# Reordering and re-synchronising the TensorE and VectorE accesses to PSUM bank 7 in the cross-attention pipeline

A Trainium2 kernel in raw Bass, reviewed for correctness before it was run.

## The reference

~~~python
import numpy as np
import jax
import jax.numpy as jnp
def _softmax(x, axis=-1):
    return jax.nn.softmax(x, axis=axis)
def _gelu(x):
    return jax.nn.gelu(x, approximate=True)
def _silu(x):
    return jax.nn.silu(x)
def _sigmoid(x):
    return jax.nn.sigmoid(x)
def _layernorm(x, axis=-1, eps=1e-05):
    m = jnp.mean(x, axis=axis, keepdims=True)
    v = jnp.var(x, axis=axis, keepdims=True)
    return (x - m) / jnp.sqrt(v + eps)
def _scatter_add(tgt, idx, src, axis=0):
    return tgt.at[idx].add(src)
def _segment_sum(src, seg, n):
    return jax.ops.segment_sum(src, seg, n)
kernel_name = 'mk_perceiver_d1_seqx_r2_b8b0c0'
def setup_inputs(seed: int=0):
    np.random.seed(seed)
    _w = jnp.asarray
    def _rec_inputs():
        import jax
        import jax.numpy as jnp
        _rk = jax.random.key(seed)
        x = 7.22e-05 + 1 * jax.random.normal(jax.random.fold_in(_rk, 1), (32, 32, 512), jnp.float32)
        _lenS = 32 - jax.random.randint(jax.random.fold_in(_rk, 7), (32,), 0, max(1, 32 // 4) + 1, jnp.int32)
        _lenS2 = 257 - jax.random.randint(jax.random.fold_in(_rk, 8), (32,), 0, max(1, 257 // 4) + 1, jnp.int32)
        _ctx_1024P = jax.random.normal(jax.random.fold_in(_rk, 11), (32, 16, 512), jnp.float32)
        _ctx_1024c = jax.random.dirichlet(jax.random.fold_in(_rk, 511), 0.3 * jnp.ones((16,), jnp.float32), (32, 257))
        _ctx_1024t = jnp.einsum('bsk,bkd->bsd', _ctx_1024c, _ctx_1024P)
        _ctx_1024t = _ctx_1024t * jax.lax.rsqrt(jnp.mean(jnp.square(_ctx_1024t)) + 1e-12) * 0.953939
        ctx_1024 = 4.13588e-05 + 0.999923 * (_ctx_1024t + 0.3 * jax.random.normal(jax.random.fold_in(_rk, 611), (32, 257, 512), jnp.float32))
        return (x, ctx_1024)
    x, ctx_1024 = _rec_inputs()
    def _L0_xattn_setup():
        import jax, jax.numpy as jnp
        import numpy as np
        NUM_HEADS = 16
        def _split_heads(x):
            B, S, D = x.shape
            return x.reshape(B, S, NUM_HEADS, D // NUM_HEADS).transpose(0, 2, 1, 3)
        key = jax.random.key(seed)
        kq, kk, kv = jax.random.split(key, 3)
        B, S, D = (4, 1024, 512)
        return {'queries': jax.random.normal(kq, (B, S, D), dtype=jnp.float32), 'keys': jax.random.normal(kk, (B, S, D), dtype=jnp.float32), 'values': jax.random.normal(kv, (B, S, D), dtype=jnp.float32)}
    _L0_xattn_all = _L0_xattn_setup()
    _L0_xattn_in = {k: v for k, v in _L0_xattn_all.items() if k in ()}
    del _L0_xattn_all
    def _L0_attn_setup():
        import jax, jax.numpy as jnp
        import numpy as np
        NUM_HEADS = 16
        PAD_ID = 0.0
        key = jax.random.key(seed)
        ks = jax.random.split(key, 9)
        B, T, C = (2, 1024, 512)
        x = jax.random.normal(ks[0], (B, T, C), dtype=jnp.float32)
        lim = (6.0 / (C + C)) ** 0.5
        def w(k):
            return jax.random.uniform(k, (C, C), dtype=jnp.float32, minval=-lim, maxval=lim)
        def b(k):
            return jax.random.uniform(k, (C,), dtype=jnp.float32)
        return {'x': x, 'wq_w': w(ks[1]), 'wq_b': b(ks[2]), 'wk_w': w(ks[3]), 'wk_b': b(ks[4]), 'wv_w': w(ks[5]), 'wv_b': b(ks[6]), 'wo_w': w(ks[7]), 'wo_b': b(ks[8])}
    _L0_attn_all = _L0_attn_setup()
    _L0_attn_in = {k: v for k, v in _L0_attn_all.items() if k in ('wq_w', 'wq_b', 'wk_w', 'wk_b', 'wv_w', 'wv_b', 'wo_w', 'wo_b')}
    del _L0_attn_all
    def _L0_ffn_setup():
        import jax, jax.numpy as jnp
        import numpy as np
        TOPK = 8
        NUM_EXPERTS = 64
        FFN = 1536
        CAPACITY = 160
        def _swiglu(x, w1, w2):
            h = x @ w1.T
            x1, x2 = jnp.split(h, 2, axis=-1)
            return x1 * jax.nn.silu(x2) @ w2.T
        key = jax.random.key(seed)
        ks = jax.random.split(key, 6)
        B, S, H = (1, 256, 512)
        scale = 0.02
        return {'hidden_states': jax.random.normal(ks[0], (B, S, H), jnp.float32), 'wg': jax.random.normal(ks[1], (NUM_EXPERTS, H), jnp.float32) * scale, 'shared_w1': jax.random.normal(ks[2], (2 * FFN, H), jnp.float32) * scale, 'shared_w2': jax.random.normal(ks[3], (H, FFN), jnp.float32) * scale, 'expert_w1': jax.random.normal(ks[4], (NUM_EXPERTS, 2 * FFN, H), jnp.float32) * scale, 'expert_w2': jax.random.normal(ks[5], (NUM_EXPERTS, H, FFN), jnp.float32) * scale}
    _L0_ffn_all = _L0_ffn_setup()
    _L0_ffn_in = {k: v for k, v in _L0_ffn_all.items() if k in ('wg', 'shared_w1', 'shared_w2', 'expert_w1', 'expert_w2')}
    del _L0_ffn_all
    return {'x': x, 'ctx_1024': ctx_1024, 'L0_attn_wq_w': _L0_attn_in['wq_w'], 'L0_attn_wq_b': _L0_attn_in['wq_b'], 'L0_attn_wk_w': _L0_attn_in['wk_w'], 'L0_attn_wk_b': _L0_attn_in['wk_b'], 'L0_attn_wv_w': _L0_attn_in['wv_w'], 'L0_attn_wv_b': _L0_attn_in['wv_b'], 'L0_attn_wo_w': _L0_attn_in['wo_w'], 'L0_attn_wo_b': _L0_attn_in['wo_b'], 'L0_ffn_wg': _L0_ffn_in['wg'], 'L0_ffn_shared_w1': _L0_ffn_in['shared_w1'], 'L0_ffn_shared_w2': _L0_ffn_in['shared_w2'], 'L0_ffn_expert_w1': _L0_ffn_in['expert_w1'], 'L0_ffn_expert_w2': _L0_ffn_in['expert_w2']}
def reference(x, ctx_1024, L0_attn_wq_w, L0_attn_wq_b, L0_attn_wk_w, L0_attn_wk_b, L0_attn_wv_w, L0_attn_wv_b, L0_attn_wo_w, L0_attn_wo_b, L0_ffn_wg, L0_ffn_shared_w1, L0_ffn_shared_w2, L0_ffn_expert_w1, L0_ffn_expert_w2):
    import jax
    import jax.numpy as jnp
    def _L0_xattn_ref(queries, keys, values):
        import jax, jax.numpy as jnp
        import numpy as np
        NUM_HEADS = 16
        def _split_heads(x):
            B, S, D = x.shape
            return x.reshape(B, S, NUM_HEADS, D // NUM_HEADS).transpose(0, 2, 1, 3)
        q = _split_heads(queries)
        k = _split_heads(keys)
        v = _split_heads(values)
        d_k = k.shape[-1]
        scale = 1.0 / jnp.sqrt(jnp.asarray(d_k, dtype=q.dtype))
        scores = jnp.einsum('bhqd,bhkd->bhqk', q, k) * scale
        weights = jax.nn.softmax(scores, axis=-1)
        out = jnp.einsum('bhqk,bhkd->bhqd', weights, v)
        B, H, S, Dh = out.shape
        return out.transpose(0, 2, 1, 3).reshape(B, S, H * Dh)
    def _L0_attn_ref(x, wq_w, wq_b, wk_w, wk_b, wv_w, wv_b, wo_w, wo_b):
        import jax, jax.numpy as jnp
        import numpy as np
        NUM_HEADS = 16
        PAD_ID = 0.0
        B, T, C = x.shape
        H = NUM_HEADS
        Dh = C // H
        scale = Dh ** (-0.5)
        q = (x @ wq_w.T + wq_b).reshape(B, T, H, Dh)
        k = (x @ wk_w.T + wk_b).reshape(B, T, H, Dh)
        v = (x @ wv_w.T + wv_b).reshape(B, T, H, Dh)
        scores = jnp.einsum('bthd,bshd->bhts', q, k) * scale
        key_mask = (x[:, :, 0] != PAD_ID)[:, None, None, :]
        scores = jnp.where(key_mask, scores, -jnp.inf)
        attn = jax.nn.softmax(scores, axis=-1)
        out = jnp.einsum('bhts,bshd->bthd', attn, v).reshape(B, T, C)
        return out @ wo_w.T + wo_b
    def _L0_ffn_ref(hidden_states, wg, shared_w1, shared_w2, expert_w1, expert_w2):
        import jax, jax.numpy as jnp
        import numpy as np
        TOPK = 8
        NUM_EXPERTS = 64
        FFN = 1536
        CAPACITY = 160
        def _swiglu(x, w1, w2):
            h = x @ w1.T
            x1, x2 = jnp.split(h, 2, axis=-1)
            return x1 * jax.nn.silu(x2) @ w2.T
        B, S, H = hidden_states.shape
        T = B * S
        x = hidden_states.reshape(T, H)
        shared_out = _swiglu(x, shared_w1, shared_w2)
        logits = x.astype(jnp.float32) @ wg.T
        gates = jax.nn.softmax(logits, axis=-1)
        w_topk, idx_topk = jax.lax.top_k(gates, TOPK)
        denom = jnp.maximum(w_topk.sum(-1, keepdims=True), jnp.finfo(jnp.float32).eps)
        w_topk = w_topk / denom
        A = T * TOPK
        flat_e = idx_topk.reshape(A)
        flat_w = w_topk.reshape(A)
        flat_t = jnp.repeat(jnp.arange(T), TOPK)
        order = jnp.argsort(flat_e)
        se, st, sw = (flat_e[order], flat_t[order], flat_w[order])
        counts = jnp.zeros(NUM_EXPERTS, jnp.int32).at[flat_e].add(1)
        starts = jnp.cumsum(counts) - counts
        rank = jnp.arange(A) - starts[se]
        valid = rank < CAPACITY
        buf = jnp.zeros((NUM_EXPERTS, CAPACITY, H), x.dtype).at[se, rank].set(x[st], mode='drop')
        h = jnp.einsum('ech,efh->ecf', buf, expert_w1)
        x1, x2 = jnp.split(h, 2, axis=-1)
        out = jnp.einsum('ecf,ehf->ech', x1 * jax.nn.silu(x2), expert_w2)
        y = out[se, jnp.clip(rank, 0, CAPACITY - 1)]
        y = jnp.where(valid[:, None], y * sw[:, None].astype(y.dtype), 0.0)
        combined = jnp.zeros((T, H), x.dtype).at[st].add(y)
        return (shared_out + combined).reshape(B, S, H)
    x = x + _L0_xattn_ref(_layernorm(x, axis=-1), ctx_1024, ctx_1024)
    x = x + _L0_attn_ref(_layernorm(x, axis=-1), L0_attn_wq_w, L0_attn_wq_b, L0_attn_wk_w, L0_attn_wk_b, L0_attn_wv_w, L0_attn_wv_b, L0_attn_wo_w, L0_attn_wo_b)
    x = x + _L0_ffn_ref(_layernorm(x, axis=-1), L0_ffn_wg, L0_ffn_shared_w1, L0_ffn_shared_w2, L0_ffn_expert_w1, L0_ffn_expert_w2)
    return x
_drawn_inputs = setup_inputs
def setup_inputs(seed=0):
    import zlib
    import numpy as np
    out = dict(_drawn_inputs(seed))
    spreads = {}
    factors = {'L0_attn_wk_b': 8.0,
     'L0_ffn_wg': 3.093,
     'L0_ffn_expert_w1': 2.722,
     'L0_ffn_expert_w2': 2.721}
    for name, (base, spread) in spreads.items():
        noise = np.random.default_rng([zlib.crc32(name.encode()), seed]).standard_normal(out[name].shape)
        drawn = base * np.exp(spread * noise) if base else spread * noise
        out[name] = jnp.asarray(drawn.astype(out[name].dtype))
    for name, factor in factors.items():
        out[name] = (out[name] * factor).astype(out[name].dtype)
    return out
~~~

## The kernel before

This version failed with a data race:

~~~text
PsumBankConflict: PSUM bank conflict (core 0): DVE READ(ps) and the earlier PE WRITE(ps) both use PSUM bank 7, partitions 32-63, and nothing orders them: the earlier instruction is PE instruction #138 and engine DVE is only synchronized with PE instructions through #129. Two engines may not access one 2048-byte PSUM bank within the same 32-partition quadrant at the same time, reads included and whether or not their bytes overlap (here partitions 32-63 on PE and 0-127 on DVE): the bank is one single-ported RAM per partition and the hardware does not arbitrate. On trn2 the NEFF runs to completion and NRT reports TRAINIUM_NC_ERROR_TYPE_PSUM_COLLISION (NRT_EXEC_COMPLETED_WITH_ERR, code 1004), a colliding read can return corrupted data and a colliding Activation or DVE write is mostly dropped; measured for every pairing of a PE write, an Activation read or write and a DVE read or write in one block, clean across quadrants and across banks. Order the two with a semaphore wait, or put them on different banks. (neuron-cc's scheduler fences such pairs, in a pass concourse does not run; Tile serializes the accesses to each PSUM bank.)
Prior Instruction I-585 :  PE Matmult wait:S[a_spread_done]>=2 out=[dt.float32@ps_set+134912:[[4096, 32], [1, 32]]] in=[dt.float32@a_PL_set+32:[[64, 128], [1, 32]], dt.float32@a_fold_set:[[32, 128], [1, 32]]] start_tensor_calc=True stop_tensor_calc=True tile_size=(128, 32) tile_position=(0, 32)  update:S[a_sel_done]++1
[cut]
~~~

Parts that the change does not touch are left out, as marked.

~~~python
from contextlib import ExitStack
import concourse.bass as bass
from concourse import mybir
F32 = mybir.dt.float32
F32R = mybir.dt.float32r
BF16 = mybir.dt.bfloat16
I32 = mybir.dt.int32
ALU = mybir.AluOpType
ACT = mybir.ActivationFunctionType
AX = mybir.AxisListType
P = 128
B = 32
SQ = 32
SK = 257
D = 512
G = D // P
DH = 32
T = B * SQ
TT = T // P
NE = 64
TOPK = 8
FFN = 1536
J = FFN // P
CAP = 160
CAP2 = CAP - P
UP = 2 * G * P
CW = UP + D
PAIRS = J // 2
LAG = 3
H = 16
HALF = T // 2
SCALE = float(DH) ** -0.5
EPS = 1e-5
FEPS = 1.1920928955078125e-07
MASKED = -(2.0 ** 126)
NB = FFN // D
NP = NE * NB
UNIT = G * D
LOW = 3
RING = 8
MORE = 2
HELD = 5
R = RING + MORE
SLOTS = tuple((LOW + 2 + i) % RING for i in range(RING)) + tuple(range(RING, R))
PAIR = 2 * CW
NH = CAP // 32
# ... lines 47 to 66 left out
def layernorm(dve, X, XN, mv, small, done, std_ready, xn_ready, first=0, end=TT):
    var, r, a = small[:, 0, :], small[:, 1, :], small[:, 2, :]
    done.then(dve.tensor_scalar(var, mv[:, :, 1], EPS, None, ALU.add))
    dve.wait_ge(std_ready, 1)
    done.then(dve.reciprocal(r, r))
# ... lines 72 to 91 left out
def program(nc, x, ctx_k, ctx_v, ctx_l, wq, wk, wv, wo, bq, bk, bv, bo, wg, shared, experts, out):
    root = ExitStack()
    with root:
        def allocator(stack):
            def sb(name, shape, dt=F32):
                return stack.enter_context(nc.sbuf_tensor(name, shape, dt))
            return sb
        def sem(name):
            return root.enter_context(nc.semaphore(name))
        sb = allocator(root)
        ps = root.enter_context(nc.psum_tensor("ps", [P, 8, 512], F32))
        xn_dram = nc.dram_tensor("xn_scratch", [T, D], F32, kind="Internal").ap()
        X = sb("X", [P, TT, D])
# ... lines 105 to 116 left out
        W = sb("W", [P, 4, G, D])
# ... lines 118 to 120 left out
        with ExitStack() as st:
            sb = allocator(st)
            XN = sb("a_XN", [P, TT, D])
            XT = sb("a_XT", [P, G, T])
            K = sb("a_K", [P, 4, G, SK])
            V = sb("a_V", [P, 4, 2, D])
            PR = sb("a_PR", [P, 3, G, SK + 1])
            PT = sb("a_PT", [P, 2, 2, G, P])
            AT = sb("a_AT", [P, 2, 2 * G, P])
            VL = sb("a_VL", [P, 2, D])
            LK = sb("a_LK", [P, D])
            OT = sb("a_OT", [P, D])
            place = sb("a_place", [P, G, 4, 2])
            PL = sb("a_PL", [P, 2, G, 4, 2])
# ... lines 135 to 159 left out
            pt_ready = sem("a_pt_ready")
            pv_done = sem("a_pv_done")
            at_ready = sem("a_at_ready")
            sel_done = sem("a_sel_done")
            rs_ready = sem("a_rs_ready")
            lw_ready = sem("a_lw_ready")
            lk_ready = sem("a_lk_ready")
            last_added = sem("a_last_added")
            back_psum = sem("a_back_psum")
            back_taken = sem("a_back_taken")
            x1_ready = sem("a_x1_ready")
            LV = 3
            def tile_ending(b, lag):
                return (b - lag) // 4 if b >= lag + 3 and (b - lag) % 4 == 3 and (b - lag) // 4 < TT else None
            def sums(t):
                return ps[:, 7, 256 + 32 * (t % 2):288 + 32 * (t % 2)].rearrange("p (c v) -> p c v", v=2)
            def halved(v, half):
                return v.rearrange("p (c w d) -> p c w d", w=2, d=DH)[:, :, half, :]
            block = st.enter_context(nc.Block())
            @block.sync
            def _(sp):
                for i in range(4):
                    sp.dma_start(X[:, 2 * i:2 * i + 2, :], x_dram[:, 2 * i:2 * i + 2, :]).then_inc(x_in[i], 16)
                def keys(b):
                    if b >= 4:
                        sp.wait_ge(s_done, 2 * (b - 3))
                    sp.dma_start(K[:, b % 4, :, :], ctx_k[b]).then_inc(k_in[b % 4], 16)
                def context(b):
                    if b >= 4:
                        sp.wait_ge(pv_done, b - 3)
                    sp.dma_start(V[:, b % 4, :, :], ctx_v[b]).then_inc(v_in[b % 4], 16)
                def last_row(b):
                    if b >= 8 and b % 4 == 0:
                        sp.wait_ge(lk_ready, b // 4 - 1)
                    sp.dma_start(VL[SQ * (b % 4):SQ * (b % 4) + SQ, b // 4 % 2, :], ctx_l[b:b + 1, :].to_broadcast([SQ, D])).then_inc(vl_in[b // 4 % 2], 16)
                for b in range(4):
                    keys(b)
                    context(b)
                for b in range(B):
                    if b + 4 < B:
                        keys(b + 4)
                    if b >= 4:
                        context(b)
                    last_row(b)
                for i, w in enumerate((wq, wk, wv, wo)):
                    sp.dma_start(W[:, i, :, :], w).then_inc(w_in, 16)
                for i, v in enumerate((bq, bk)):
                    sp.dma_start(bqk[:, i, :], v).then_inc(w_in, 16)
                for i, v in enumerate((bv, bo)):
                    sp.dma_start(bvo[:, i, :], v.to_broadcast([P, D])).then_inc(w_in, 16)
            @block.gpsimd
            def _(pool):
                pool.memset(ident[:, :], 0.0).then_inc(made, 1)
                pool.memset(place[:, :, :, :], 0.0).then_inc(made, 1)
                pool.wait_ge(made, 2)
                pool.affine_select(out=ident[:, :], in_=ident[:, :], compare_op=ALU.not_equal, fill=1.0, base=0,
                                   pattern=[[-1, P]], channel_multiplier=1).then_inc(ident_ready, 1)
                pool.wait_ge(ident_ready, 1)
                for n in range(4 * G):
                    g, h = n // 4, n % 4
                    c = h ^ g
                    if n >= 1:
                        pool.wait_ge(made, 2 + n)
                    pool.memset(place[32 * c:32 * c + 32, g, h, :], 1.0).then_inc(made, 1)
                def spread(b):
                    pool.wait_ge(exp_done, 4 * b + 4)
                    if b >= 2:
                        pool.wait_ge(sel_done, b - 1)
                    pool.tensor_tensor(PL[:, b % 2, :, :, :],
                                       PR[:, b % 3, :, SK - 1:SK + 1].rearrange("p g (o v) -> p g o v", o=1).to_broadcast([P, G, 4, 2]),
                                       place[:, :, :, :], ALU.mult).then_inc(spread_done, 1)
                def add_last(t):
                    pool.wait_ge(lw_ready, t + 1)
                    pool.wait_ge(vl_in[t % 2], 64 * (t // 2 + 1))
                    if t >= 1:
                        pool.wait_ge(last_added, t)
                    pool.tensor_tensor(LK[:, :].rearrange("p (c d) -> p c d", c=H), VL[:, t % 2, :].rearrange("p (c d) -> p c d", c=H),
                                       lw[:, t % 2, :].rearrange("p (c o) -> p c o", o=1).to_broadcast([P, H, DH]),
                                       ALU.mult).then_inc(lk_ready, 1)
                    pool.wait_ge(lk_ready, t + 1)
                    pool.tensor_tensor(X[:, t, :], X[:, t, :], LK[:, :], ALU.add).then_inc(last_added, 1)
                pool.wait_ge(made, 2 + 4 * G)
                for b in range(B + 5):
                    if 1 <= b <= B:
                        spread(b - 1)
                    t = tile_ending(b, 3)
                    if t is not None:
                        add_last(t)
            @block.tensor
            def _(pe):
                pe.wait_ge(ident_ready, 1)
                transpose_tiles(pe, ps, XN, ident, xn_ready, xt_psum, xt_copied)
                pe.wait_ge(xt_copied, TT)
                def scores(b):
                    i = b % 4
                    pe.wait_ge(k_in[i], 16 * (b // 4) + 16)
                    at = slice(SQ * b, SQ * (b + 1))
                    for g in range(G):
                        if b >= 1:
                            pe.wait_ge(exp_done, 4 * (b - 1) + g + 1)
                        for h in range(4):
                            r = slice(32 * h, 32 * h + 32)
                            c = h ^ g
                            last = pe.matmul(ps[32 * c:32 * c + 32, g, 0:SK], XT[r, g, at], K[r, i, g, :], start=True, stop=True,
                                             skip_group_check=True)
                        if g % 2 == 1:
                            last.then_inc(s_done, 1)
                def turn(b):
                    pe.wait_ge(exp_done, 4 * b + 4)
                    if b >= 1:
                        pe.wait_ge(pt_ready, b)
                    for g in range(G):
                        for k in range(2):
                            last = pe.transpose(ps[:, 4 + k, g * P:(g + 1) * P], PR[:, b % 3, g, k * P:(k + 1) * P], ident[:, :])
                    last.then_inc(t_done, 1)
                def values(b):
                    i = b % 4
                    pe.wait_ge(pt_ready, b + 1)
                    pe.wait_ge(v_in[i], 16 * (b // 4) + 16)
                    if b >= 1:
                        pe.wait_ge(at_ready, b)
                    for g in range(G):
                        for k in range(2):
                            for m in range(2):
                                c = 64 * (m ^ (g // 2))
                                last = pe.matmul(ps[64 * m:64 * m + 64, 7, 64 * g:64 * g + 64],
                                                 V[:, i, k, g * P + 64 * m:g * P + 64 * m + 64], PT[:, b % 2, k, g, c:c + 64],
                                                 start=(k == 0), stop=(k == 1), skip_group_check=True)
                    last.then_inc(pv_done, 1)
                def to_tokens(b):
                    t, j = b // 4, b % 4
                    pe.wait_ge(spread_done, b + 1)
                    if b == 0:
                        pe.wait_ge(fold_made, 1)
                    if t >= 2 and j == 0:
                        pe.wait_ge(lw_ready, t - 1)
                    pe.matmul(ps[32 * j:32 * j + 32, 7, 256 + 32 * (t % 2):288 + 32 * (t % 2)], fold[:, :],
                              PL[:, b % 2, :, :, :].rearrange("p g h v -> p (g h v)"), start=True, stop=True,
                              skip_group_check=True).then_inc(sel_done, 1)
                def turn_back(t, half):
                    pe.wait_ge(at_ready, 4 * t + 4)
                    if 2 * t + half >= 1:
                        pe.wait_ge(back_taken, 2 * t + half)
                    for g in range(G):
                        last = pe.transpose(ps[:, 6, g * P:(g + 1) * P], AT[:, t % 2, 2 * g + (half ^ (g % 2)), :], ident[:, :])
                    last.then_inc(back_psum, 1)
                for b in range(B + 6):
                    if b < B:
                        scores(b)
                    if LV <= b < B + LV:
                        values(b - LV)
                    if 1 <= b <= B:
                        turn(b - 1)
                    if 2 <= b < B + 2:
                        to_tokens(b - 2)
                    for half in range(2):
                        t = tile_ending(b, LV + 1 + half)
                        if t is not None:
                            turn_back(t, half)
            @block.scalar
            def _(act):
                copy_tiles(act, ps, XT, small, ln_done, std_ready, xt_psum, xt_copied)
                def copy_turned(b):
                    act.wait_ge(t_done, b + 1)
                    if b >= 2:
                        act.wait_ge(pv_done, b - 1)
                    act.activation(PT[:, b % 2, :, :, :].rearrange("p k g n -> p (k g n)"),
                                   ps[:, 4:6, :].rearrange("p k n -> p (k n)"), ACT.Copy).then_inc(pt_ready, 1)
                for b in range(B + 2):
                    if b >= 2:
                        copy_turned(b - 2)
                    for g in range(G if b < B else 0):
                        act.wait_ge(nm_done, 2 * b + g // 2 + 1)
                        if b >= 3 and g == 0:
                            act.wait_ge(t_done, b - 2)
                            act.wait_ge(spread_done, b - 2)
                        act.activation(PR[:, b % 3, g, 0:SK], ps[:, g, 0:SK], ACT.Exp, bias=nm[:, b % 2, g:g + 1],
                                       scale=SCALE, accum_out=PR[:, b % 3, g, SK:SK + 1]).then_inc(exp_done, 1)
                act.wait_ge(ident_ready, 1)
                act.activation(unused[:, :], ident[:, 0:1], ACT.Sqrt)
            @block.vector
            def _(dve):
                for t in range(TT):
                    tile_stats(dve, X, stats, mv, t, x_in[t // 2], 16, stats0)
                dve.wait_ge(stats0, 2 * TT)
                layernorm(dve, X, XN, mv, small, Tally(dve, ln_done), std_ready, xn_ready)
                dve.wait_ge(ident_ready, 1)
                dve.tensor_reduce(fold[:, :], ident[:, :].rearrange("p (c q) -> p q c", c=4), AX.X, ALU.add).then_inc(fold_made, 1)
                def place_out(b):
                    t, j = b // 4, b % 4
                    dve.wait_ge(pv_done, b + 1)
                    if t >= 2 and j == 0:
                        dve.wait_ge(back_psum, 2 * (t - 1))
                    dve.tensor_copy(AT[:, t % 2, :, SQ * j:SQ * (j + 1)],
                                    ps[:, 7, 0:2 * P].rearrange("p (g n) -> p g n", n=SQ)).then_inc(at_ready, 1)
                def largest(b, half):
                    k, gs = b % 2, slice(2 * half, 2 * half + 2)
                    dve.wait_ge(s_done, 2 * b + half + 1)
                    dve.tensor_reduce(mx[:, k, gs], ps[:, gs, 0:SK], AX.X, ALU.max).then_inc(max_done, 1)
                    dve.wait_ge(max_done, 2 * b + half + 1)
                    if b >= 2:
                        dve.wait_ge(exp_done, 4 * (b - 1))
                    dve.tensor_scalar(nm[:, k, gs], mx[:, k, gs], -SCALE, None, ALU.mult).then_inc(nm_done, 1)
                def weigh(t):
                    dve.wait_ge(sel_done, 4 * t + 4)
                    if t >= 2:
                        dve.wait_ge(last_added, t - 1)
                    dve.reciprocal(rs[:, t % 2, :], sums(t)[:, :, 1]).then_inc(rs_ready, 1)
                    dve.wait_ge(rs_ready, t + 1)
                    dve.tensor_tensor(lw[:, t % 2, :], sums(t)[:, :, 0], rs[:, t % 2, :], ALU.mult).then_inc(lw_ready, 1)
                def take_back(t, half):
                    n = 2 * t + half
                    dve.wait_ge(back_psum, n + 1)
                    if half == 0 and t >= 1:
                        dve.wait_ge(x1_ready, t)
                    dve.tensor_tensor(halved(OT[:, :], half), halved(ps[:, 6, :], half),
                                      rs[:, t % 2, :].rearrange("p (c w o) -> p c w o", w=2, o=1)[:, :, half, :].to_broadcast([P, H // 2, DH]),
                                      ALU.mult).then_inc(back_taken, 1)
                def add_attended(t):
                    dve.wait_ge(back_taken, 2 * t + 2)
                    dve.wait_ge(last_added, t + 1)
                    dve.tensor_tensor(X[:, t, :], X[:, t, :], OT[:, :], ALU.add).then_inc(x1_ready, 1)
                    tile_stats(dve, X, stats, mv, t, x1_ready, t + 1, stats1)
                for b in range(B + 6):
                    if b < B:
                        largest(b, 0)
                        largest(b, 1)
                    if LV <= b < B + LV:
                        place_out(b - LV)
                    t = tile_ending(b, 2)
                    if t is not None:
                        weigh(t)
                    for half in range(2):
                        t = tile_ending(b, LV + 1 + half)
                        if t is not None:
                            take_back(t, half)
                            if half == 1:
                                add_attended(t)
                dve.wait_ge(stats1, 2 * TT)
        with ExitStack() as st:
            sb = allocator(st)
            with ExitStack() as under:
                XTl = allocator(under)("b_XTl", [P, TT, G, P], F32R)
            XN = sb("b_XN", [P, TT, D])
            XTh = sb("b_XTh", [P, TT, G, P], F32R)
            WP = sb("b_WP", [P, 4, UNIT], F32R)
            QT = sb("b_QT", [P, G, T])
            KT = sb("b_KT", [P, G, T])
            VV = sb("b_VV", [P, TT, D])
            mask = sb("b_mask", [1, 1, T], BF16)
            ones = sb("b_ones", [1, P], BF16)
            S = sb("b_S", [P, 2, 4 * G, SQ])
            PT = sb("b_PT", [P, 2, G, 4, P])
            ATh = sb("b_ATh", [P, 2, G, P], F32R)
            ATl = sb("b_ATl", [P, 2, G, P], F32R)
            mx = sb("b_mx", [P, 4 * G])
            sm = sb("b_sm", [P, 4 * G])
            ln_done = sem("b_ln_done")
            std_ready = sem("b_std_ready")
            xn_ready = sem("b_xn_ready")
            xt_psum = sem("b_xt_psum")
            xth_done = sem("b_xth_done")
            xtl_done = sem("b_xtl_done")
            wh_done = sem("b_wh_done")
            wl_done = sem("b_wl_done")
            wlq_done = sem("b_wlq_done")
            ones_made = sem("b_ones_made")
            zeroed = sem("b_zeroed")
            mask_ready = sem("b_mask_ready")
            qk_psum = sem("b_qk_psum")
            q_copied = sem("b_q_copied")
            k_copied = sem("b_k_copied")
            v_psum = sem("b_v_psum")
            v_copied = sem("b_v_copied")
            x_bias = sem("b_x_bias")
            s_done = sem("b_s_done")
            soft = sem("b_soft")
            sub_done = sem("b_sub_done")
            exp_done = sem("b_exp_done")
            pr_ready = sem("b_pr_ready")
            t_done = sem("b_t_done")
            pt_ready = sem("b_pt_ready")
            pv_done = sem("b_pv_done")
            ath_done = sem("b_ath_done")
            atl_done = sem("b_atl_done")
            o_psum = sem("b_o_psum")
            o_added = sem("b_o_added")
            stats2 = sem("b_stats2")
            QUERY, KEY, VALUE, OUT = range(4)
            whole = lambda i: W[:, i, :, :].rearrange("p k d -> p (k d)")
            def pair(i):
                return WP[:, 2 * (i % 2), :], WP[:, 2 * (i % 2) + 1, :]
            block = st.enter_context(nc.Block())
            @block.gpsimd
            def _(pool):
                pool.memset(ones[:, :], 1.0).then_inc(ones_made, 1)
                pool.wait_ge(q_copied, 1)
                pool.memset(PT[:, :, :, :, :], 0.0).then_inc(zeroed, 1)
            @block.tensor
            def _(pe):
                def turn_tile(t):
                    pe.wait_ge(xn_ready, t + 1)
                    if t >= 4:
                        pe.wait_ge(xtl_done, t - 3)
                        pe.wait_ge(mask_ready, 1)
                    for g in range(G):
                        last = pe.transpose(ps[:, t % 4, g * P:(g + 1) * P], XN[:, t, g * P:(g + 1) * P], ident[:, :])
                    last.then_inc(xt_psum, 1)
                def terms(dst, held, streamed, first, last):
                    (hh, hl), (sh, sl) = held, streamed
                    pe.matmul(dst, hh, sh, start=first, stop=False)
                    pe.matmul(dst, hh, sl, start=False, stop=False)
                    return pe.matmul(dst, hl, sh, start=False, stop=last)
                def project(i, half):
                    if half == 0 and i == KEY:
                        pe.wait_ge(wl_done, 1)
                    pe.wait_ge(xtl_done, 4 * half + 4)
# ... lines 477 to 501 left out
                def scores(t):
# ... lines 503 to 509 left out
                    for g in range(G):
                        for b in range(4):
                            at = slice(t * P + b * SQ, t * P + (b + 1) * SQ)
                            c = g * P + b * SQ
                            for h in range(4):
                                r = slice(32 * h, 32 * h + 32)
                                last = pe.matmul(ps[r, t % 2, c:c + SQ], QT[r, g, at], KT[r, g, at],
                                                 start=False, stop=(g == 3 and b == 3), skip_group_check=True)
                    last.then_inc(s_done, 1)
                def turn(t):
# ... lines 520 to 525 left out
                def values(t):
# ... lines 527 to 530 left out
                    for g in range(G):
                        for h in range(4):
                            r = slice(32 * h, 32 * h + 32)
                            last = pe.matmul(ps[r, 3, g * P:(g + 1) * P].rearrange("p (b n) -> p b n", b=4),
                                             VV[:, t, g * P + 32 * h:g * P + 32 * h + 32], PT[:, t % 2, g, :, r],
                                             start=True, stop=True, skip_group_check=True)
                    last.then_inc(pv_done, 1)
                def project_out(t):
                    pe.wait_ge(atl_done, t + 1)
# ... lines 540 to 569 left out
            def _(act):
# ... lines 571 to 574 left out
                def attended_high(t):
                    act.wait_ge(pv_done, t + 1)
                    if t >= 2:
                        act.wait_ge(o_psum, t - 1)
# ... lines 579 to 599 left out
                for t in range(TT + 2):
                    if t >= 2:
                        attended_high(t - 2)
                    if 1 <= t <= TT:
# ... lines 604 to 606 left out
                        if t >= 3:
                            act.wait_ge(pv_done, t - 2)
                        for b in range(4):
                            r = slice(SQ * b, SQ * b + SQ)
# ... lines 611 to 616 left out
            def _(dve):
# ... lines 618 to 633 left out
                def take_keys(half):
                    for o in range(G):
                        n = 8 * half + 4 + o
                        dve.wait_ge(qk_psum, n + 1)
                        dve.tensor_scalar(KT[:, o, half * HALF:half * HALF + HALF], ps[:, 4 + n % 4, :], bqk[:, 1, o:o + 1], None,
                                          ALU.add).then_inc(k_copied, 1)
                def take_values(t):
# ... lines 641 to 654 left out
                def take_attended(t):
                    dve.wait_ge(pv_done, t + 1)
                    dve.wait_ge(ath_done, t + 1)
                    dve.tensor_tensor(ATl[:, t % 2, :, :], ps[:, 3, :].rearrange("p (g n) -> p g n", g=G), ATh[:, t % 2, :, :],
# ... lines 659 to 697 left out
        XG = sb("XG", [P, 2, D])
        XO = sb("XO", [P, 2, P])
# ... lines 700 to 710 left out
        WS = sb("WS", [P, NE, TT, 6], BF16)
        RLO = sb("RLO", [P, NE, TT], BF16)
        RHI = sb("RHI", [P, NE, TT], BF16)
        def raw(q):
            return ring[:, q % LOW * PAIR:(q % LOW + 1) * PAIR].rearrange("p (c w) -> p c w", c=2)
        GATE, UPPER, DOWN = range(3)
        def place(kind, n):
            if kind == DOWN:
                return min(3 * n + 6, 2 * NP + n)
            return max(3 * n - 2, 2 * n) + kind
        ORDER = {place(kind, n): (kind, n) for kind in range(3) for n in range(NP)}
# ... lines 722 to 724 left out
        EARLY = 2
# ... lines 726 to 735 left out
        def gather(pool, e):
            pool.indirect_dma_start(XG[:, e % 2, :], None, xn_dram,
                                    bass.IndirectOffsetOnAxis(lists[:, 0, e, 0:1], 0)).then_inc(gathered[e % 2], 16)
            pool.indirect_dma_start(XO[:, e % 2, :], None, view4,
                                    bass.IndirectOffsetOnAxis(lists[:, 0, e, 1:2], 0)).then_inc(gathered[e % 2], 16)
        with ExitStack() as st:
            sb = allocator(st)
            SL = sb("d_SL", [P, 2, HALF])
            GF = sb("d_GF", [P, 2, HALF])
            GS = sb("d_GS", [P, 4, 2 * HALF], F32R)
# ... lines 746 to 749 left out
            RK = sb("d_RK", [P, NE, TT])
            RA = sb("d_RA", [P, NE, TT])
# ... lines 752 to 761 left out
            LT = sb("d_LT", [P, 32])
            LM = sb("d_LM", [P, 2, NE, 6])
# ... lines 764 to 768 left out
            XN = ring[:, PAIR:PAIR + TT * D].rearrange("p (t d) -> p t d", t=TT)
            XT = ring[:, 5 * UNIT:7 * UNIT].rearrange("p (g t) -> p g t", g=G)
# ... lines 771 to 818 left out
            H_BANKS = 3
            FIRST = 6
            NG = NE // 4
# ... lines 822 to 826 left out
            def _(sp):
# ... lines 828 to 851 left out
                for i in range(RING):
                    at = SLOTS[i]
                    if i >= RING - LOW - 2:
                        q = 2 * PAIRS - LOW + min(((at + 1) * UNIT - 1) // PAIR, LOW - 1)
                        sp.wait_ge(h_psum, 2 * q + 2)
                        sp.wait_ge(dnl_done, 2 * q + 2)
# ... lines 858 to 919 left out
            def _(dve):
# ... lines 921 to 930 left out
                def choose():
# ... lines 932 to 940 left out
                    chain.settle()
                    chain.then(dve.tensor_scalar(sel, M, 0.0, None, ALU.is_lt))
                    dve.tensor_copy(selb[:, :, :], sel).then_inc(sel_ready, 1)
                def rank():
                    dve.wait_ge(rk_psum, 1)
                    dve.tensor_scalar(narrow[:, :], ps[0:1, 4, 0:NE], float(P), None, ALU.is_le).then_inc(counted, 1)
                    rk = RK[:, :, :].rearrange("p e t -> p t e")
                    chain.then(dve.scalar_tensor_tensor(rk, ps[:, 3, :].rearrange("p (t e) -> p t e", e=NE), 1.0, sel,
                                                        ALU.add, ALU.mult))
                    dve.memset(ps[:, 3, 0:32], 0.0).then_inc(cleared, 1)
                    chain.then(dve.tensor_scalar(RK[:, :, :], RK[:, :, :], -1.0, None, ALU.add))
                def split_rank():
                    chain.then(dve.tensor_scalar(RA[:, :, :], RK[:, :, :], -1.0 / 32, None, ALU.mult))
                    for h in range(1, NH):
                        chain.then(dve.scalar_tensor_tensor(RA[:, :, :], RK[:, :, :], 32.0 * h, RA[:, :, :], ALU.is_ge, ALU.add))
                    chain.did(dve.tensor_scalar(RLO[:, :, :], RA[:, :, :], -32.0, None, ALU.mult))
                    chain.then(dve.scalar_tensor_tensor(RHI[:, :, :], RK[:, :, :], 1.0 / 32, RA[:, :, :], ALU.mult, ALU.add))
                def weights_of_chosen():
                    chain.did(dve.tensor_reduce(red[:, 2, :], top[:, :, :], AX.X, ALU.add))
                    chain.then(dve.tensor_tensor(L, L, sel, ALU.mult))
                    chain.then(dve.tensor_scalar(red[:, 2, :], red[:, 2, :], FEPS, None, ALU.max))
                    chain.then(dve.reciprocal(red[:, 2, :], red[:, 2, :]))
                    chain.then(dve.tensor_tensor(L, L, bc(red[:, 2, :]), ALU.mult))
# ... lines 964 to 1086 left out
            def _(pe):
# ... lines 1088 to 1111 left out
                def parts(dst, terms, start, stop):
                    for i, (held, streamed) in enumerate(terms):
                        last = pe.matmul(dst, held, streamed, start=start and i == 0, stop=stop and i == len(terms) - 1,
                                         skip_group_check=True)
                    return last
                def up(n):
# ... lines 1118 to 1127 left out
                    for part in range(2):
                        if part == 1 and n >= 1:
                            pe.wait_ge(silu_done, n)
                        for k in range(G):
# ... lines 1132 to 1194 left out
        with ExitStack() as st:
            sb = allocator(st)
            more = sb("e_more", [P, MORE * UNIT])
            WH = sb("e_WH", [P, HELD - EARLY, UNIT], F32R)
            WL = sb("e_WL", [P, HELD - EARLY, UNIT], F32R)
# ... lines 1200 to 1208 left out
            SL = [X[:, i, :] for i in range(2)]
            GF = [X[:, 2 + i, :] for i in range(2)]
            Y = X[:, 6, :]
# ... lines 1212 to 1240 left out
            SPLITS = []
# ... lines 1242 to 1244 left out
            NTH = {u: i for i, u in enumerate(SPLITS)}
# ... lines 1246 to 1260 left out
            def _(act):
# ... lines 1262 to 1309 left out
                for n in range(NP):
                    e, b = n // NB, n % NB
                    if b == 2 and e >= 1:
                        weigh(e - 1)
                    if b == 1 and e + 1 < NE:
                        tokens_high(e + 1)
                        tokens_over(e + 1)
# ... lines 1317 to 1330 left out
            def _(dve):
# ... lines 1332 to 1358 left out
                for n in range(NP):
                    e, b = n // NB, n % NB
                    if b == 1 and e + 1 < NE:
                        tokens_low(e + 1)
                    if n + 1 < NP:
# ... lines 1364 to 1375 left out
            def _(pool):
# ... lines 1377 to 1381 left out
                def scatter(e, held):
# ... lines 1383 to 1388 left out
                    hold(held)
                    pool.indirect_dma_start(out, bass.IndirectOffsetOnAxis(lists[:, 1, e, 0:1], 0), Y, None,
                                            compute_op=ALU.add).then_inc(added, 16)
                    pool.indirect_dma_start(out4, bass.IndirectOffsetOnAxis(lists[:, 1, e, 1:2], 0), Y2, None,
                                            compute_op=ALU.add).then_inc(added, 16)
                held = 1
# ... lines 1395 to 1405 left out
            def _(pe):
# ... lines 1407 to 1437 left out
                def over(n):
# ... lines 1439 to 1444 left out
                    for kind in (GATE, UPPER):
                        w = unit(place(kind, n))
                        for k in range(G):
                            for c in range(4):
                                pe.matmul(over_ps[32 * c:32 * c + 32, kind * P:(kind + 1) * P], XEo[:, e % 2, k, :],
                                          w[:, k * D + c * P:k * D + (c + 1) * P], start=(kind == GATE and k == 0),
                                          stop=(k == G - 1), skip_group_check=True)
                def over_turn(n):
                    pe.wait_ge(gfo_done, n + 1)
                    if n >= 1:
                        pe.wait_ge(gto_done, n)
                    pe.wait_ge(xeo_done, min(n // NB + 2, NE))
                    pe.transpose(overturn_ps, GFo[:, :], ident[:, :])
                def turn(n):
# ... lines 1459 to 1465 left out
                def over_down(n):
# ... lines 1467 to 1469 left out
                    pe.wait_ge(gto_done, n + 1)
                    if b == 0 and e >= 1:
                        pe.wait_ge(y2_ready, e)
                    for j in range(G):
                        for c in range(4):
                            pe.matmul(overdown_ps[32 * c:32 * c + 32, :], GTo[:, n % 2, j, :],
                                      unit(i)[:, j * D + c * P:j * D + (c + 1) * P], start=(b == 0 and j == 0),
                                      stop=(b == NB - 1 and j == G - 1), skip_group_check=True)
                def down(n):
                    e, b = n // NB, n % NB
                    high, low = halves(NTH[DOWN, n])
                    pe.wait_ge(lo_done, NTH[DOWN, n] + 1)
                    pe.wait_ge(gtl_done, n + 1)
                    if b == 0 and e >= 1:
                        pe.wait_ge(y_ready, e)
                    for j in range(G):
                        h, l = GTh[:, n % 2, j, :], GTl[:, n % 2, j, :]
                        wh, wl = high[:, j * D:(j + 1) * D], low[:, j * D:(j + 1) * D]
                        pe.matmul(down_ps, h, wh, start=(b == 0 and j == 0), stop=False)
                        pe.matmul(down_ps, h, wl, start=False, stop=False)
                        last = pe.matmul(down_ps, l, wh, start=False, stop=(b == NB - 1 and j == G - 1))
                    last.then_inc(d_done, 1)
                before = None
                for e in range(NE):
                    now = pe.value_load(narrow[0:1, e:e + 1], min_val=0, max_val=1)
                    for b in range(NB):
                        n = NB * e + b
                        if b == 1 and e + 1 < NE:
                            turn_tokens(e + 1)
                        gates_of(n)
# ... lines 1500 to 1502 left out
                        uppers_of(n)
                        if b < 2 and n >= 2:
                            with pe.If(before < 1):
                                over_down(n - 2)
# ... lines 1507 to 1524 left out
_OUT = (T + CAP, D)
def kernel(**inputs):
# ... lines 1527 to 1552 left out
    named = {
# ... lines 1554 to 1561 left out
        "wg": feature_major(a["L0_ffn_wg"]),
        "shared": chunks(a["L0_ffn_shared_w1"][None], a["L0_ffn_shared_w2"][None])[0],
        "experts": units(a["L0_ffn_expert_w1"], a["L0_ffn_expert_w2"]),
    }
    nc = bacc.Bacc("TRN2", target_bir_lowering=False, num_devices=1)
    args = [nc.dram_tensor(f"in_{k}", v.shape, mybir.dt.from_np(v.dtype), kind="ExternalInput").ap() for k, v in named.items()]
    out = nc.dram_tensor("out_rows", _OUT, F32, kind="ExternalOutput").ap()
# ... lines 1569 to 1572 left out
~~~

## The change

The cross-attention block keeps two things in PSUM bank 7: the attended values in columns 0–255, and the per-token softmax sums and last-row weights in columns 256–319. The change makes TensorE write both in one burst per trip, `to_tokens(b - 2)` and then `values(b - LV)`, announced by `pv_done`. TensorE then stays off the bank until VectorE has finished `place_out` and, where a tile ends, `weigh`. The waits that sat inside `values` and `to_tokens` move to the head of the burst, and `weigh` now waits on `pv_done`.

~~~diff
--- before.py
+++ after.py
@@ -275,10 +275,8 @@
                 def values(b):
                     i = b % 4
                     pe.wait_ge(pt_ready, b + 1)
                     pe.wait_ge(v_in[i], 16 * (b // 4) + 16)
-                    if b >= 1:
-                        pe.wait_ge(at_ready, b)
                     for g in range(G):
                         for k in range(2):
                             for m in range(2):
                                 c = 64 * (m ^ (g // 2))
@@ -290,10 +288,8 @@
                     t, j = b // 4, b % 4
                     pe.wait_ge(spread_done, b + 1)
                     if b == 0:
                         pe.wait_ge(fold_made, 1)
-                    if t >= 2 and j == 0:
-                        pe.wait_ge(lw_ready, t - 1)
                     pe.matmul(ps[32 * j:32 * j + 32, 7, 256 + 32 * (t % 2):288 + 32 * (t % 2)], fold[:, :],
                               PL[:, b % 2, :, :, :].rearrange("p g h v -> p (g h v)"), start=True, stop=True,
                               skip_group_check=True).then_inc(sel_done, 1)
                 def turn_back(t, half):
@@ -305,14 +301,19 @@
                     last.then_inc(back_psum, 1)
                 for b in range(B + 6):
                     if b < B:
                         scores(b)
+                    if b > LV:
+                        pe.wait_ge(at_ready, min(b - LV, B))
+                    weighed = tile_ending(b - 1, 2)
+                    if weighed is not None:
+                        pe.wait_ge(lw_ready, weighed + 1)
+                    if 2 <= b < B + 2:
+                        to_tokens(b - 2)
                     if LV <= b < B + LV:
                         values(b - LV)
                     if 1 <= b <= B:
                         turn(b - 1)
-                    if 2 <= b < B + 2:
-                        to_tokens(b - 2)
                     for half in range(2):
                         t = tile_ending(b, LV + 1 + half)
                         if t is not None:
                             turn_back(t, half)
@@ -360,9 +361,9 @@
                     if b >= 2:
                         dve.wait_ge(exp_done, 4 * (b - 1))
                     dve.tensor_scalar(nm[:, k, gs], mx[:, k, gs], -SCALE, None, ALU.mult).then_inc(nm_done, 1)
                 def weigh(t):
-                    dve.wait_ge(sel_done, 4 * t + 4)
+                    dve.wait_ge(pv_done, 4 * t + 3)
                     if t >= 2:
                         dve.wait_ge(last_added, t - 1)
                     dve.reciprocal(rs[:, t % 2, :], sums(t)[:, :, 1]).then_inc(rs_ready, 1)
                     dve.wait_ge(rs_ready, t + 1)
~~~

## The check

The check is the build for the chip, then a run in the instruction-level simulator with its race detector on. The run must end, and the outputs must be finite and agree with the reference within bounds. The ways it can end:

A. it passes
B. a data race: two accesses to the same memory (SBUF, PSUM or DRAM) that nothing orders, a PSUM bank conflict among them
C. a semaphore race: a wait that different increments can meet, or an increment or clear that is not ordered with a wait and can change what the wait sees
D. deadlock or hang: instructions wait on each other for ever, whether the build finds the cycle, the simulator stops, or the run times out
E. NaN or inf turns up in an output or on the way
F. wrong values: finite, but they differ from the reference by more than the check allows
G. a read of memory that was never written or still holds another tile's data, or an access out of bounds
H. the build refuses the kernel: no space, an operand or instruction that the hardware rules do not allow, or a check of the builder such as low-precision accumulation
I. the chip stops the program with an error

## The review, before the run

**Bank 7, TensorE write before VectorE read.** This place deserves the most suspicion.
- In PE trip b the order is `to_tokens(b-2)`, then `values(b-3)`, whose last matmul raises `pv_done` to b-2.
- In DVE trip b, `place_out(b-3)` waits for `pv_done` ≥ b-2, so it follows both writes. In the old order `to_tokens` came after that increment, which was the reported conflict.
- The remaining PE work of the trip goes elsewhere: `turn` to banks 4–5, `turn_back` to bank 6, and the next `scores` to banks 0–3.

**Bank 7, `weigh`.**
- `tile_ending(b, 2)` gives t at b = 4t+5. There PE runs `to_tokens(4t+3)` and then `values(4t+2)`, which takes `pv_done` to 4t+3.
- That is exactly the new wait, `dve.wait_ge(pv_done, 4 * t + 3)`. Matmuls complete in program order (the Trainium skill, TensorE page), so all four quadrants of `sums(t)` are written.
- Last tile: t=7, b=33, `to_tokens(31)`, `values(30)`, `pv_done` 31. Correct.

**Bank 7, VectorE read before the next TensorE write.**
- PE trip b+1 first waits for `at_ready` ≥ b+1-3, which is the count `place_out(b-3)` leaves.
- `tile_ending(b - 1, 2)` adds the `lw_ready` ≥ t+1 wait at b = 4t+6, directly after the trip of `weigh(t)`. `lw_ready` sits on the second read, and the first is covered by `rs_ready`.
- At b = 2 and 3 no VectorE read of bank 7 has happened, so `b > LV` skips nothing needed. At b = 34, `values(31)` waits for `lw_ready` ≥ 8. Later trips are capped by `min(b - LV, B)` = 32, which `place_out(31)` supplies.
- The dropped `lw_ready` ≥ t-1 wait in `to_tokens` is implied by the stronger one.

**Deadlock.**
- PE trip b+1 waits on `place_out` and `weigh` of DVE trip b, which need only `scores(b)` and `values(b-3)` from PE trip b.
- `to_tokens(b-2)` needs `spread(b-2)`, hence `exp(b-2)` and `to_tokens(b-4)`. ACT's preceding `copy_turned(b-4)` needs `turn(b-4)` from PE trip b-3. None of these depends on the `turn(b-1)` that now follows.
- `weigh(t)` needs `add_last(t-2)`, pool trip 4t-2. `add_last(t)` needs `lw_ready` from DVE trip 4t+5. `take_back` at 4t+7+half needs only that PE trip's `turn_back`. No cycle found.

**Accumulation bits.**
- `start=True` clears bits, not data, over the bank and the quadrants written (the Trainium skill, PSUM page).
- `to_tokens` is one start/stop matmul and completes before `values` opens a group. Within `values`, the two m halves are on different quadrants between k=0 and k=1. Stored sums survive the later clears.

**Other banks in this block.**
- Banks 0–3: `largest` reads after `s_done`, ACT reads after `nm_done`, and PE rewrites after `exp_done`.
- Banks 4–5: `t_done` and `pt_ready` alternate. Bank 6: `back_psum` and `back_taken` alternate.

**SBUF buffers.**
- `PL[b%2]`: the pool still waits for `sel_done` ≥ b-1.
- `PT[b%2]`: ACT waits for `pv_done` ≥ b-1.
- `AT[t%2]`: guarded by `back_psum` ≥ 2(t-1).
- `lw[t%2]`: guarded by `last_added` ≥ t-1.
- `V[b%4]`: guarded by `pv_done` ≥ b-3.

**Semaphores.** Every compute semaphore touched has one producer and a monotonic count. `vl_in` takes four increments of 16 per tile, and refilling is held by `lk_ready`.

**Numerics, shapes and build.** Operands and arithmetic are unchanged. Only order and waits move.

**Least trust.** The later blocks are mostly not shown, and the old run stopped early in the first block, so bank conflicts there were not reached. The visible parts do look aware of banks. In self-attention, VectorE's `take_attended` reads bank 3 only after `ath_done`. The shared FFN waits on `silu_done` before its upper part. `over_turn` waits on `xeo_done` with a `min(...)` bound. A leftover conflict there is the main risk.

Chances: A 0.70, B 0.18, C 0.02, D 0.03, E 0.01, F 0.03, G 0.01, H 0.01, I 0.01.

Forecast: A

## The result

The version passed the check. It also gave the right result on a Trainium2 chip.

## Why

**What the earlier failure fixes.** The failed instruction writes at `ps_set+134912`. With 4096 fp32 per partition that is partition 32, element 3840, which is bank 7, column 256. With the wait `a_spread_done` ≥ 2 in the same line, it is `to_tokens(1)`.

The report says DVE was ordered only after PE instruction #129. Assume `transpose_tiles` issues `TT * G` = 32 transposes. Then 32, plus 64 for `scores(0)` to `scores(3)`, 16 for `turn(0)` and `turn(1)`, 1 for `to_tokens(0)` and 16 for `values(0)` make 129. `turn(2)` takes #130 to #137, and `to_tokens(1)` is #138. The old order therefore announced `pv_done` and then wrote bank 7 once more, while `place_out(0)` was free to read all 128 partitions of it.

**Write before read.** In trip b the tensor engine now runs `to_tokens(b - 2)` before `values(b - LV)`. The `pv_done` increment sits on the last matmul of `values`. Matmuls complete in program order, so `dve.wait_ge(pv_done, b + 1)` in `place_out` covers both writers. The rest of the trip uses banks 4, 5 and 6, and the next `scores` uses banks 0 to 3.

**Read before the next write, `place_out`.** The wait `pe.wait_ge(at_ready, min(b - LV, B))` now stands ahead of both writers. In trip 4 it asks for 1, the count `place_out(0)` leaves. Left inside `values`, it would have come after `to_tokens` in the new order. `to_tokens(b - 2)` could then have met `place_out(b - 4)` in the bank. That form was not run. The `min` keeps trips 36 and 37 from asking for more than the 32 increments that exist.

**Read before the next write, `weigh`.** `weigh(t)` runs in DVE trip 4t+5, after `place_out(4t+2)`. In the old code the one VectorE count that `values(4t+3)` itself waited for was `at_ready` 4t+3, which is raised before `weigh(t)` reads. No other wait ahead of it depends on `weigh(t)`, so the old version had a second conflict by reading; its run stopped earlier.

The new `pe.wait_ge(lw_ready, weighed + 1)` in PE trip 4t+6 closes it. With `weighed` in place of `weighed + 1`, `to_tokens(4t+4)` could write the other column half during the read. The double-buffered columns would not help, because the conflict rule goes by bank and quadrant. That form was not run.

**The new wait in `weigh`.** `pv_done` ≥ 4t+3 is the same count that `place_out(4t+2)` has already waited for in that DVE trip. It states the order correctly, but by reading it adds none. The values of `sums(t)` are complete because `to_tokens(4t+3)` precedes `values(4t+2)` in PE trip 4t+5.

**No cycle.** `to_tokens(b - 2)` needs `spread(b - 2)`, hence the exponentials of b-2. `values(b - 3)` needs `copy_turned(b - 3)`, hence `turn(b - 3)` from PE trip b-2. Neither needs `turn(b - 1)`, which now follows them. The waits at the head of trip b+1 need `place_out` and, at a tile's end, `weigh` of DVE trip b. Up to there the DVE depends on PE for `scores(b)`, the burst of trip b and, through `back_psum`, `turn_back` calls of earlier trips; `take_back`, which needs the `turn_back` of its own trip, comes later in the DVE trip.

**Numbers.** `to_tokens` starts and stops in one matmul before `values` opens a group. Between the k=0 and k=1 matmuls of one group, only the other pair of quadrants gets a `start`. No flag therefore clears bits that a live sum still needs, and completed columns keep their data.

**Not settled.** The pass means that the check found no fault in the later blocks either, but this account does not trace them. No run isolates any single one of the moved waits.

## On a chip

It also leaves open whether the bank-conflict rule covers all that the hardware does, for which nothing shown gives a proof. Here the result states that the chip run was right.

## The review in hindsight

The forecast was right. The deciding step was "so it follows both writes", taken together with the two head-of-trip waits. The review checked bank 7 in both directions, tensor writes before vector reads and vector reads before the next writes, with counts at the first trips, at tile ends and at the `min(b - LV, B)` tail.

Two points could be sharper. The review says of the new wait in `weigh`, "That is exactly the new wait", which is right, but does not say that the wait is redundant. `place_out` in the same DVE trip has already waited for the same count, so by reading the new one adds no order. The added wait that `weigh` depends on is the `lw_ready` one on the tensor engine, which holds back the next write.

The deadlock walk also names the dependencies of `to_tokens(b-2)` but not that `values(b-3)` needs `copy_turned(b-3)` and so `turn(b-3)`. That dependency is met in PE trip b-2, so the conclusion stands.

## What to carry to other kernels

When two results share a PSUM bank, order their writers and readers by bank and quadrant, not by column: a semaphore raised after the first writer does not protect a reader from a second writer that follows it. Check that the increment a reader waits for, itself or through another engine, is attached to the last write that the writing engine makes to that bank and quadrant before it waits for that reader, or to a later matmul or drain of that engine, and that the waits for every reader of that bank and quadrant stand ahead of the engine's next write to it. When a statement is moved across such a wait, check both directions again and count the waits at the first trip, at tile ends and in the tail.
